# A change to a kernel

A Trainium2 kernel in raw Bass. Each change is traced through the code before it is run; then its result is given, and at the end why.

## The inputs

From the reference program:

~~~python
kernel_name = 'mk_gnn_resnorm_d1_gnn_r8_ec00a8'
~~~

The reference program's inputs, by name, type and shape:

~~~text
x: float32 [6250, 128]
src: int32 [200000]
dst: int32 [200000]
edge_attr_128: float32 [200000, 128]
L0_gnn_Wq: float32 [8, 128, 16]
L0_gnn_Wk: float32 [8, 128, 16]
L0_gnn_Wv: float32 [8, 128, 16]
L0_gnn_Wke: float32 [8, 128, 16]
L0_gnn_Wve: float32 [8, 128, 16]
L0_gnn_gq: float32 [8, 16]
L0_gnn_bq: float32 [8, 16]
L0_gnn_gk: float32 [8, 16]
L0_gnn_bk: float32 [8, 16]
L0_gnn_gv: float32 [8, 16]
L0_gnn_bv: float32 [8, 16]
L0_gnn_gke: float32 [8, 16]
L0_gnn_bke: float32 [8, 16]
L0_gnn_gve: float32 [8, 16]
L0_gnn_bve: float32 [8, 16]
L0_gnn_relk_W: float32 [32, 16]
L0_gnn_relk_b: float32 [16]
L0_gnn_relk_g: float32 [16]
L0_gnn_relk_beta: float32 [16]
L0_gnn_relv_W: float32 [32, 16]
L0_gnn_relv_b: float32 [16]
L0_gnn_relv_g: float32 [16]
L0_gnn_relv_beta: float32 [16]
L0_gnn_z_W: float32 [16, 16]
L0_gnn_z_b: float32 [16]
L0_gnn_z_g: float32 [16]
L0_gnn_z_beta: float32 [16]
~~~

## The kernel

This version passes the check below. Parts that the changes do not touch are left out, as marked.

~~~python
import numpy as np
import concourse.bass as bass
from concourse import mybir
from contextlib import ExitStack
P = 128
N, E, F, H, D = 6250, 200000, 128, 8, 16
C = D - 1
HC = H * C
TILES = 4
GE = TILES * P
GROUPS = -(-E // GE)
KT = -(-E // (P * P))
ROWS = KT * P
KF_P = E // ROWS
FULL_T = E // P
PART_E = E - FULL_T * P
BLOCKS = -(-N // P)
NODES = BLOCKS * P
LAST = N - (BLOCKS - 1) * P
EPS = 1e-5
AW = H * (2 * C + 1)
CHUNKS = P // H
CT = -(-(-(-E // P)) // CHUNKS)
CE = CT * P
PLACES = CHUNKS * CE
BIG = 1.0e30
FAR = 8000
OUT_RANK = 256.0
ZERO_ROW = GROUPS * GE
SUM_ROWS = ZERO_ROW + P + ROWS
QROWS = N + P
BATCH = 3
BE = BATCH * GE
BATCHES = -(-GROUPS // BATCH)
FEAT_PAD = BATCHES * BE - E
NW = 3 * HC + F + 2 * HC
FB = 4
ONES = 0x3F803F80
UNROLL = 12
PEEL = 25
STORE_LAG = 12
CB = P // CHUNKS
CODE_SETS = -(-BLOCKS // CB)
FIRSTS_AT = 385
NSUB = 14
SUB = CE // NSUB
PARTS = [(0, 1), (1, 2), (2, 4), (4, 8), (8, 11), (11, NSUB)]
HALF = KT * P
CHAIN_AT = GROUPS + 3
ROWS_AT = GROUPS + 7
CHAIN_SETS = [(0, 0), (0, 4), (HALF, 0), (HALF, 4), (0, 8), (HALF, 8)]
CHAIN_PARTS = [(0, 8), (8, 12), (12, KT)]
ZG = 1
ALU_MULT, ALU_ADD = mybir.AluOpType.mult, mybir.AluOpType.add
def edge_attention(nc, a, out):
    f32, bf16, i32, u32 = mybir.dt.float32, mybir.dt.bfloat16, mybir.dt.int32, mybir.dt.uint32
    ctx = ExitStack()
    with ctx:
        def sb(name, shape, dt=f32):
            return ctx.enter_context(nc.sbuf_tensor(name, shape, dt))
        def dram(name, shape, dt=f32):
            return nc.dram_tensor(name, shape, dt, kind="Internal").ap()
# ... lines 63 to 73 left out
        banks = ctx.enter_context(nc.psum_tensor("banks", [P, 8, 512], f32))
        bank = [banks[:, i, :] for i in range(8)]
        ident = sb("ident", [P, P])
# ... lines 77 to 87 left out
        degree = sb("degree", [P, BLOCKS])
# ... lines 89 to 92 left out
        def sb_mid(name, shape, dt=f32):
            return mid.enter_context(nc.sbuf_tensor(name, shape, dt))
# ... lines 95 to 103 left out
        def sb_late(name, shape, dt=f32):
            return ctx.enter_context(nc.sbuf_tensor(name, shape, dt, side="right"))
# ... lines 106 to 116 left out
def chain_views(t):
    x = t["x"]
    st = x[:, PARTS[3][0] * SUB:PARTS[3][0] * SUB + 2 * HALF]
    at = PARTS[3][0] * SUB + 2 * HALF + 32
    return x[:, at:at + 2 * HALF], st, x[:, at + 2 * HALF:at + 3 * HALF]
def chain_in(nc, t, units, bank):
    for j, (base, tile) in enumerate(units):
        w = min(P, AW - base // KT)
        last = nc.tensor.transpose(bank[0:w, j * P:(j + 1) * P], t["firsts"][:, tile, base // KT:base // KT + w], t["ident"][:])
    return last
def chain_back(nc, t, tiles, bank):
    _, st_t, _ = chain_views(t)
    for j, tile in enumerate(tiles):
        for half in range(2):
            w = min(P, AW - half * P)
            at = (2 * j + half) * P
            last = nc.tensor.transpose(bank[:, at:at + w], st_t[0:w, half * HALF + tile * P:half * HALF + (tile + 1) * P], t["ident"][0:w, 0:w])
    return last
def chain_scan(v, t, part, half):
    xt_t, st_t, more = chain_views(t)
    w = min(P, AW - half * P)
    lo, hi = CHAIN_PARTS[part][0] * P, CHAIN_PARTS[part][1] * P
    at = half * HALF
    return v.tensor_tensor_scan(out=st_t[0:w, at + lo:at + hi], data0=more[0:w, lo:hi], data1=xt_t[0:w, at + lo:at + hi],
                                initial=st_t[0:w, at + lo - 1:at + lo] if lo else 0.0, op0=ALU_MULT, op1=ALU_ADD)
def chain_copy(sc_, t, tiles, bank):
    got = bank[:, 0:len(tiles) * 2 * P].rearrange("p (k c) -> p k c", c=2 * P)[:, :, 0:AW]
    return sc_.activation(t["firsts"][:, tiles[0]:tiles[-1] + 1, :], got, mybir.ActivationFunctionType.Copy)
class Phase:
    def __init__(self, nc):
        self.nc, self.scope, self.sems = nc, ExitStack(), []
    def sb(self, name, shape, dt=mybir.dt.float32):
        return self.scope.enter_context(self.nc.sbuf_tensor(name, shape, dt))
    def sem(self, name):
        self.sems.append(self.nc.alloc_semaphore(name=name))
        return self.sems[-1]
    def close(self, clear):
        self.scope.close()
        if clear:
            self.nc.clear_and_free_semaphores(clear)
def start(nc, a, t):
    f32, bf16, i32, u32 = mybir.dt.float32, mybir.dt.bfloat16, mybir.dt.int32, mybir.dt.uint32
    ALU, ACT, AX = mybir.AluOpType, mybir.ActivationFunctionType, mybir.AxisListType
    banks, bank, ident, table = t["banks"], t["bank"], t["ident"], t["table"]
    ph = Phase(nc)
    sb, sem = ph.sb, ph.sem
    PAIRS = BLOCKS // 2
    NP = PAIRS + 1
    assert BLOCKS % 2 == 1
    SLOTS = 4
    SETS = -(-BLOCKS // SLOTS)
    PICKS = [(0, 16), (16, 34), (34, BLOCKS)]
    XR = 4
    SETS_AT = 12
    SET_AT = {c: [k for k in range(SETS) if min(9 * k // 8, SETS_AT) == c] for c in range(SETS_AT + 1)}
    LB_AT = SETS_AT
    FEAT_AT, FRESH_AT, KEY_AT = 16, 18, 20
    RANK_AT = 1
    ZEROS_AT = 15
# ... lines 176 to 274 left out
    xb = sb("n_x", [P, XR, 2, F])
    xt = sb("n_xt", [P, 2, 2, F])
    sq = sb("n_sq", [P, 2, 3 * HC])
    var = sb("n_var", [P, 2, 3 * H])
    lnv = sb("n_lnv", [P, 2, 3 * H])
# ... lines 280 to 312 left out
    EDGES, CONSTS, MASKS = 13, 27 + C, 8
    SMALLS = 5 + 2 + 2 + 10 + 3
# ... lines 315 to 322 left out
    def picked(b0, b1):
        w = 2 * KT + 1
        return bank[3 + PICKS.index((b0, b1)) % 2][:, 0:(b1 - b0) * w].rearrange("p (b c) -> p b c", c=w)
    def pair(n):
        if not 0 <= n < NP:
            return None
        return (2 * n, 2, P) if n < PAIRS else (BLOCKS - 1, 1, LAST)
    with nc.allow_non_contiguous_dma(reason="small weight and index layouts"), nc.Block(no_gpsimd_drain=True) as block:
        @block.sync
        def _(sp):
# ... lines 333 to 336 left out
            LOW = 96
# ... lines 338 to 349 left out
            def load_x(n):
                if pair(n):
                    b, nb, rows = pair(n)
                    if n >= XR:
                        sp.wait_ge(s_xt, n - XR + 1)
                    sp.dma_start(xb[0:rows, n % XR, 0:nb, :], a["x"][P * b:P * b + nb * rows, :].rearrange("(b p) f -> p b f", p=rows)).then_inc(s_x[n % XR], 16)
# ... lines 356 to 491 left out
        ALL_MASKS = MASKS + 4
# ... lines 493 to 496 left out
            def link(ins):
                done[0] += 1
                ins.then_inc(s_chain, 1)
                dve.wait_ge(s_chain, done[0])
# ... lines 501 to 564 left out
            def tiles_of(i):
                b0, b1 = PICKS[i]
                dve.wait_ge(s_pick, i + 1)
                link(v.tensor_tensor(out=cmp_t[:, b0:b1, :], in0=n_f[:, b0:b1].unsqueeze(2).to_broadcast([P, b1 - b0, KT]),
                                     in1=picked(b0, b1)[:, :, 0:KT], op=ALU.subtract))
                link(v.tensor_tensor(out=cmp_t[:, b0:b1, :], in0=cmp_t[:, b0:b1, :], in1=picked(b0, b1)[:, :, KT:2 * KT], op=ALU.is_gt))
                link(v.tensor_reduce(out=t_f[:, b0:b1], in_=cmp_t[:, b0:b1, :], axis=AX.X, op=ALU.add))
                link(v.tensor_tensor(out=t_f[:, b0:b1], in0=t_f[:, b0:b1], in1=picked(b0, b1)[:, :, 2 * KT], op=ALU.add))
                v.tensor_copy(out=t_i[:, b0:b1], in_=t_f[:, b0:b1]).then_inc(s_t, 1)
# ... lines 574 to 613 left out
            def count(k):
                nb = min(SLOTS, BLOCKS - SLOTS * k)
                bs = slice(SLOTS * k, SLOTS * k + nb)
                dve.wait_ge(s_hit[k], 16 * nb)
                if k >= 1:
                    dve.wait_ge(s_cnt, k)
                v.tensor_copy(out=w_of[:, bs], in_=hits[:, bs, P]).then_inc(s_wof, 1)
                for i in range(nb):
                    b = SLOTS * k + i
                    last = v.tensor_scalar(out=cmp4[:, i, :], in0=hits[:, b, 0:P], scalar1=n_f[:, b:b + 1], scalar2=0.0, op0=ALU.is_lt, op1=ALU.add,
                                           accum_out=cnt[:, b:b + 1])
                last.then_inc(s_cnt, 1)
# ... lines 626 to 642 left out
                link(v.tensor_tensor(out=t["degree"][:], in0=lb_next[:], in1=lb[:, 0:BLOCKS], op=ALU.subtract))
# ... lines 644 to 653 left out
            def features():
                dve.wait_ge(s_dstx, 1)
                v.tensor_tensor(out=sq_rank, in0=rank[:], in1=rank[:], op=ALU.mult).then_inc(s_sqr, 1)
            def low_features():
                dve.wait_ge(s_f1, 1)
                dve.wait_ge(s_sqr, 1)
                v.tensor_tensor(out=feat[:, 2, :, :], in0=sq_rank, in1=feat[:, 1, :, :], op=ALU.subtract).then_inc(s_f2, 1)
            def fresh_flags():
                v.tensor_scalar(out=flag_b[:, :, 1:P], in0=flag[:, :, 1:P], scalar1=-BIG, scalar2=None, op0=ALU.mult).then_inc(s_fresh, 1)
                v.tensor_scalar(out=flag_b[:, :, 0], in0=linked, scalar1=BIG, scalar2=-BIG, op0=ALU.mult, op1=ALU.add).then_inc(s_fresh, 1)
# ... lines 664 to 852 left out
            def pick(i):
                b0, b1 = PICKS[i]
                for b in range(b0, b1):
                    last = nc.tensor.matmul(picked(b0, b1)[:, b - b0, :], ge[:, b * P:(b + 1) * P], diff[:], start=True, stop=True)
                last.then_inc(s_pick, 1)
# ... lines 858 to 930 left out
def edges(nc, a, t):
    f32, bf16, i32, u32 = mybir.dt.float32, mybir.dt.bfloat16, mybir.dt.int32, mybir.dt.uint32
    ALU, ACT, AX = mybir.AluOpType, mybir.ActivationFunctionType, mybir.AxisListType
    table, banks, ident = t["table"], t["banks"], t["ident"]
    ph = Phase(nc)
    sb, sem = ph.sb, ph.sem
    EA, QR, RR, PR, HR, OR, AG, ZR, WR = 4, 6, 3, 6, 6, 6, 4, 3, 4
# ... lines 938 to 946 left out
    rows = sb("e_rows", [P, RR, TILES, 2 * HC])
# ... lines 948 to 988 left out
    SET_G = P // TILES
    def every(eng, body, last):
        for c in range(PEEL):
            body(c, 0, False)
        turns = (GROUPS - 1 - PEEL) // UNROLL
        with eng.Fori(0, turns) as i:
            for u in range(UNROLL):
                body(PEEL + u, i, True)
        for c in range(PEEL + UNROLL * turns, last):
            body(c, 0, False)
    def use(x, i, ring):
        return (UNROLL // ring) * i + (x // ring + 1)
    def batch(x, i):
        return (UNROLL // BATCH) * i + x // BATCH
    def is_group(x, loop):
        return loop or 0 <= x < GROUPS
    nc.clear_and_free_semaphores(t["sems"])
    passed = {n: nc.alloc_semaphore(name=n) for n in ("firsts_low", "firsts_mid", "firsts_high", "chains_loaded", "chain_T", "chain_T_copied", "chain_summed",
                                                      "chain_back", "chain_back_copied")}
    passed.update({f"x_piece{i}": nc.alloc_semaphore(name=f"x_piece{i}") for i in range(len(PARTS))})
# ... lines 1009 to 1011 left out
    def has_own_bank(x, loop):
        return not loop and x >= GROUPS - 9
    def sums_bank(x, loop, half):
        return banks[:, half, :] if has_own_bank(x, loop) else agg_ps
    def is_batch_end(x, loop):
        return is_group(x, loop) and (x % BATCH == BATCH - 1 or (not loop and x == GROUPS - 1))
    def groups_in(x, loop):
        return BATCH if loop or x % BATCH == BATCH - 1 else x % BATCH + 1
# ... lines 1020 to 1024 left out
            def load_firsts(kk):
                g0, g1 = kk * SET_G, min((kk + 1) * SET_G, GROUPS)
                sp.dma_start(firsts[0:(g1 - g0) * TILES, kk, :], first_rows[g0:g1, 0, :, :]).then_inc(s_fl if kk < 8 else s_fm if kk < KT - 1 else s_fh, 16)
# ... lines 1028 to 1030 left out
            def load_piece(k):
                a0, a1 = PARTS[k]
                b = -(-((CHUNKS - 1) * CE + a1 * SUB) // BE) - 1
                sp.wait_ge(s_qst[b % 2], 16 * (b // 2 + 1))
                sp.wait_ge(s_qst[(b - 1) % 2], 16 * ((b - 1) // 2 + 1))
                sp.dma_start(t["x"][:, a0 * SUB:a1 * SUB], qk_rows[:, a0 * SUB:a1 * SUB]).then_inc(s_x[k], 16)
                sp.dma_start(fresh[:, a0 * SUB:a1 * SUB], flags[:, a0 * SUB:a1 * SUB].unsqueeze(0).to_broadcast([H, CHUNKS, (a1 - a0) * SUB])).then_inc(s_x[k], 16)
# ... lines 1038 to 1119 left out
            def chain_set(kk):
                base, tile = CHAIN_SETS[kk]
                pe.wait_ge(s_fl, 16 * 8)
                if kk >= 4:
                    pe.wait_ge(s_fm, 16 * (KT - 1 - 8))
                if kk == 0:
                    pe.wait_ge(s_ags, 2 * (GROUPS - 9))
                if kk == 1:
                    pe.wait_ge(s_oh, GROUPS)
                if kk >= 2:
                    pe.wait_ge(s_cc, kk - 1)
                chain_in(nc, t, [(base, tile + j) for j in range(4)], banks[:, 6 + kk % 2, :]).then_inc(s_ct, 1)
            def project(x, i, at, out_ps, s_out):
                for j in range(TILES):
                    last = nc.tensor.matmul(out_ps[:, j // 2, (j % 2) * 2 * HC:(j % 2 + 1) * 2 * HC], eat[:, x % 4, j * P:(j + 1) * P],
                                            t["w_edge"][:, at:at + 2 * HC], start=True, stop=True)
                last.then_inc(s_out, 1)
# ... lines 1137 to 1216 left out
            def copy_sums(x, i, loop, half):
                if is_group(x, loop):
                    n, k = UNROLL * i + x, x % AG
                    act.wait_ge(s_agg, 2 * n + half + 1)
                    if half == 0 and (loop or x >= AG):
                        act.wait_ge(s_sst[k], 16 * (use(x, i, AG) - 1))
                    nc.scalar.activation(agg[:, k, 2 * half:2 * half + 2, :].rearrange("p j c -> p (j c)"), sums_bank(x, loop, half)[:, 0:2 * AW], ACT.Copy).then_inc(s_ags, 1)
            def copy_set(kk):
                base, tile = CHAIN_SETS[kk]
                act.wait_ge(s_u, GROUPS)
                act.wait_ge(s_ct, kk + 1)
                nc.scalar.activation(chain_views(t)[0][:, base + tile * P:base + (tile + 4) * P], banks[:, 6 + kk % 2, :], ACT.Copy).then_inc(s_cc, 1)
# ... lines 1229 to 1311 left out
        def _(pool):
            g = nc.gpsimd
            g.iota(thr_i, pattern=[[CE, CHUNKS + 1]], base=0, channel_multiplier=0).then_inc(s_k, 1)
            g.iota(p_i[:, 0:1], pattern=[[0, 1]], base=0, channel_multiplier=1).then_inc(s_k, 1)
            g.iota(c_i, pattern=[[0, CB], [1, CHUNKS]], base=0, channel_multiplier=0).then_inc(s_k, 1)
            g.iota(b_i, pattern=[[1, CB], [0, H]], base=0, channel_multiplier=0).then_inc(s_k, 1)
            g.memset(ocx[:, BLOCKS:, :], 0.0).then_inc(s_k, 1)
            g.memset(firsts[:, KT - 1, :], 0.0).then_inc(s_pad, 1)
            last_node = pool.alloc_register("last_node")
            nodes_less_2 = pool.to_reg(N - 2)
            def gathers(x, i, loop, first):
                if is_group(x, loop):
                    n, k, kb = UNROLL * i + x, x % RR, (x // BATCH) % FB
                    if first == 0:
                        pool.wait_ge(s_ft[kb], 32 * (i + (x // BATCH) // FB + 1))
                        if loop or x >= RR:
                            pool.wait_ge(s_pt, n - RR + 1)
                    pool.reg_add(last_node, nodes_less_2, 1)
                    for j in (first, first + 1):
                        at = (x % BATCH) * TILES + j
                        g.indirect_dma_start(out=rows[:, k, j, :], out_offset=None, in_=table,
                                             in_offset=bass.IndirectOffsetOnAxis(ap=gcol[:, kb, at:at + 1].bitcast(u32), axis=0),
                                             bounds_check=last_node, oob_is_err=True).then_inc(s_ga[k], 16)
            def body(c, i, loop):
                gathers(c - 3, i, loop, 0)
                x = c - 9
                if is_group(x, loop):
                    n = UNROLL * i + x
                    pool.wait_ge(s_qk, n + 1)
                    pool.wait_ge(s_zw, n + 1)
                    if loop or x >= WR:
                        pool.wait_ge(s_h, n - WR + 1)
                    g.tensor_tensor(out=zw[:, x % WR, :, :, 1], in0=hh[:, x % HR, :, :, 2 * C], in1=zw[:, x % WR, :, :, 0], op=ALU.mult).then_inc(s_w2, 1)
                x = c - 8
                if is_group(x, loop):
                    n = UNROLL * i + x
                    pool.wait_ge(s_zr, n + 1)
                    if loop or x >= HR:
                        pool.wait_ge(s_agg, 2 * (n - HR) + 2)
                        pool.wait_ge(s_qkt, batch(x - HR, i) + 1)
                    g.tensor_tensor(out=hh[:, x % HR, :, :, 2 * C], in0=zs[:, x % WR, :, 2 * H:3 * H], in1=zr[:, x % WR, :, 0:H], op=ALU.mult).then_inc(s_qk, 1)
                gathers(c - 3, i, loop, 2)
            every(pool, body, GROUPS + 9)
# ... lines 1355 to 1358 left out
            def link(ins):
                done[0] += 1
                ins.then_inc(s_ch, 1)
                dve.wait_ge(s_ch, done[0])
# ... lines 1363 to 1378 left out
            link(v.tensor_scalar(out=t["nident"][:], in0=ident[:], scalar1=-1.0, scalar2=None, op0=ALU.mult))
# ... lines 1380 to 1451 left out
    ph.close([])
    return ph.sems, passed
def tail(nc, a, t, out):
    f32, bf16, i32, u32 = mybir.dt.float32, mybir.dt.bfloat16, mybir.dt.int32, mybir.dt.uint32
    ALU, ACT, AX = mybir.AluOpType, mybir.ActivationFunctionType, mybir.AxisListType
    ident, rows16, banks, bank = t["ident"], t["rows16"], t["banks"], t["bank"]
    TIL = SUB // P
    HALF_E = SUB // 2
    RS, LR = 4, 2
    NBK, XBR, KEPT, UP, GR = 4, 9, 36, 36, 4
    TURNS = -(-BLOCKS // NBK)
    GROUPS_C = CODE_SETS
    assert HALF_E * 2 == SUB and TIL <= 8 and KEPT % NBK == 0 and UP % NBK == 0 and BLOCKS - KEPT <= KT
    ph = Phase(nc)
    sb, sem = ph.sb, ph.sem
    x, fresh_room = t["x"], t["fresh_room"]
    sb("t_rooms", [P, CE + CE // 2])
    m = sb("t_m", [P, CE + 1])
    fresh = fresh_room[:].bitcast(bf16)
    ratio = sb("t_ratio", [P, RS, SUB])
    lse_sb = sb("t_lse_sb", [P, LR, TIL, P])
    sums = sb("t_sums", [P, KEPT, AW])
    xt_t = chain_views(t)[0]
    firsts, ends, idx, nident, same_c, same_b, cen = (t[k] for k in ("firsts", "ends", "idx", "nident", "same_c", "same_b", "cen"))
    back = firsts
# ... lines 1477 to 1481 left out
    beta_b = sb("t_beta_b", [P, F])
    def sums_of(n):
        b = NBK * n
        return sums[:, b:b + NBK, :] if b < KEPT else firsts[:, b - KEPT:min(b - KEPT + NBK, KT), :]
# ... lines 1486 to 1488 left out
    xb = [fresh_room[:, 10 * P + NBK * P * i:10 * P + NBK * P * (i + 1)].rearrange("p (b f) -> p b f", b=NBK) for i in range(XBR)]
    at = [0]
    def room(*shape):
        n = int(np.prod(shape))
        got = x[:, at[0]:at[0] + n]
        at[0] += n
        return got
    blocks4 = lambda ap: ap.rearrange("p (b f) -> p b f", b=NBK)
    ring = lambda n: [blocks4(room(NBK * P)) for _ in range(n)]
    o = ring(2)
    la = room(TURNS * NBK * H).rearrange("p (n b h) -> p n b h", n=TURNS, h=H)
    zr, zn, yc, agt = ring(2), ring(2), ring(2), ring(2)
    a1, ag, zq, y, yq = (blocks4(room(NBK * P)) for _ in range(5))
    small = lambda: room(NBK * H).rearrange("p (b h) -> p b h", h=H)
    ld = [small() for _ in range(2)]
    lab, lex, lln, l0, lsr, lsf, lse = (small() for _ in range(7))
    var, lnv = [small() for _ in range(2)], small()
    r = [small() for _ in range(2)]
    m1, v1, l1 = (room(NBK) for _ in range(3))
    r1 = [room(NBK) for _ in range(2)]
    assert at[0] <= CE
    passed = t["passed"]
    s_fh, s_ct, s_cc, s_cs, s_cb, s_cbc = (passed[n] for n in ("firsts_high", "chain_T", "chain_T_copied", "chain_summed", "chain_back", "chain_back_copied"))
    s_x = [passed[f"x_piece{i}"] for i in range(len(PARTS))]
    s_pre, s_ch, s_add = sem("tail_pads"), sem("tail_dve_chain"), sem("chain_added")
    s_low = sem("tail_pads_stored")
    s_oct, s_occ = sem("tail_nodes_chunks_T"), sem("tail_nodes_chunks_copied")
    s_m, s_e, s_d, s_xe, s_xd, s_s, s_ln, s_t, s_lc = (sem("run_max"), sem("minus_max"), sem("max_steps"), sem("exp_ready"),
                                                       sem("ratio_ready"), sem("run_sum"), sem("ln_ready"), sem("lse_T"), sem("lse_copied"))
    s_ls = [sem(f"lse_stored{i}") for i in range(LR)]
    s_end, s_tp, s_ab, s_abx, s_sc, s_lns, s_lin, s_lc1, s_bc, s_rep, s_bdl, s_car = (
        sem("ends_ready"), sem("ends_T"), sem("carry_steps"), sem("carry_exp"), sem("carry_sums"), sem("carry_ln"), sem("carry_rows"),
        sem("carry_col"), sem("carry_by_head"), sem("carry_spread"), sem("carry_blocks"), sem("carry_of_nodes"))
    s_sg = [sem(f"sums_gathered{i}") for i in range(GR)]
    s_lg = [sem(f"lse_gathered{i}") for i in range(GR)]
    s_xl = [sem(f"x_loaded{i}") for i in range(XBR)]
    s_bias, s_biasc = sem("biases_spread"), sem("biases_copied")
    s_o = [sem(f"out_stored{i}") for i in range(2)]
    names = ("ld lab lex lln l0 lsr lsf lse a1 a2 ag agt_ps agt z_ps relu zc_ps zq var lnv r zn xb y m1 yc yq v1 l1 r1 o").split()
    s = {n: sem("fin_" + n) for n in names}
    def turn(n):
        if not 0 <= n < TURNS:
            return None
        whole = n < TURNS - 1 or BLOCKS % NBK == 0 and LAST == P
        return (NBK, P) if whole else (BLOCKS - NBK * n, LAST)
    def landed(n):
        return 16 * (NBK * (n // GR) + turn(n)[0])
    def centred(n, rows, nb, part):
        pair = banks[rows, 3:5, :] if n % 2 == 0 else banks[rows, 5:7, :]
        both = pair.rearrange("p k (b s f) -> p k b s f", b=2, s=2)[:, :, :, part, :]
        return both if nb == NBK else both[:, 0, 0:nb, :]
    def centred_block(n, b):
        k = (3 + b // 2) if n % 2 == 0 else (5 + b // 2)
        return bank[k][:, (b % 2) * 2 * F:(b % 2 + 1) * 2 * F]
    assert TURNS * NBK - BLOCKS == 3
    with nc.allow_non_contiguous_dma(reason="rows of 512 bytes"), nc.Block(no_gpsimd_drain=True) as block:
        @block.gpsimd
        def _(pool):
            g = nc.gpsimd
            g.memset(low, -BIG).then_inc(s_pre, 1)
            last_sum = pool.alloc_register("last_sum_row")
            sums_less_2 = pool.to_reg(SUM_ROWS - 2)
            pool.reg_add(last_sum, sums_less_2, 1)
            for k in range(KT):
                pool.wait_ge(s_cbc, k // 2 + 1)
                g.indirect_dma_start(out=t["sums_d"], out_offset=bass.IndirectOffsetOnAxis(ap=t["carry_idx"][:, k:k + 1].bitcast(u32), axis=0),
                                     in_=back[:, k, :], in_offset=None,
                                     bounds_check=last_sum, oob_is_err=True, compute_op=ALU.add).then_inc(s_add, 16)
            pool.wait_ge(s_add, 16 * KT)
            def gather_sums(n):
                if n >= GR:
                    pool.wait_ge(s_sg[n % GR], landed(n - GR))
                for b in range(turn(n)[0]):
                    g.indirect_dma_start(out=sums_of(n)[:, b, :], out_offset=None, in_=t["sums_d"],
                                         in_offset=bass.IndirectOffsetOnAxis(ap=t["sum_idx"][:, NBK * n + b:NBK * n + b + 1].bitcast(u32), axis=0),
                                         bounds_check=last_sum, oob_is_err=True).then_inc(s_sg[n % GR], 16)
            def gather_lse(n):
                if n >= GR:
                    pool.wait_ge(s_lg[n % GR], landed(n - GR))
                for b in range(turn(n)[0]):
                    g.indirect_dma_start(out=la[:, n, b, :], out_offset=None, in_=t["lse_d"],
                                         in_offset=bass.IndirectOffsetOnAxis(ap=idx[:, NBK * n + b:NBK * n + b + 1].bitcast(u32), axis=0),
                                         bounds_check=last_row, oob_is_err=True).then_inc(s_lg[n % GR], 16)
            last_row = pool.alloc_register("last_lse_row")
            rows_less_2 = pool.to_reg(CE * CHUNKS - 2)
            pool.reg_add(last_row, rows_less_2, 1)
            for n in range(UP // NBK):
                gather_sums(n)
            for q in range(LR):
                pool.wait_ge(s_ls[q], 16 * len(range(q, NSUB, LR)))
            for n in range(TURNS):
                gather_lse(n)
                if 3 <= n < 3 + TURNS - UP // NBK:
                    gather_sums(UP // NBK + n - 3)
        @block.sync
        def _(sp):
            rows = t["qk_d"].rearrange("h (c e) -> (h c) e", e=CE)
            sp.wait_ge(s_pre, 1)
            sp.dma_start(t["qk_d"][:, E:PLACES], low).then_inc(s_low, 16)
            for k in (3, 4, 5):
                a0, a1_ = PARTS[k]
                if k == 3:
                    sp.wait_ge(s_cb, 7)
                if k == 4:
                    sp.wait_ge(s_add, 16 * KT)
                if k == 5:
                    sp.wait_ge(s_low, 16)
                sp.dma_start(x[:, a0 * SUB:a1_ * SUB], rows[:, a0 * SUB:a1_ * SUB]).then_inc(s_x[k], 16)
            def load(n):
                if turn(n):
                    nb, rows = turn(n)
                    sp.dma_start(xb[n % XBR][0:rows, 0:nb, :],
                                 a["x"][P * NBK * n:P * NBK * n + nb * rows, :].rearrange("(b p) f -> p b f", p=rows)).then_inc(s_xl[n % XBR], 16)
            for k in range(NSUB):
                sp.wait_ge(s_lc, 2 * (k + 1))
                sp.dma_start(t["lse_d"].rearrange("(e c) h -> e (c h)", c=CHUNKS)[k * SUB:(k + 1) * SUB, :].rearrange("(t p) c -> p t c", p=P), lse_sb[:, k % LR, :, :]).then_inc(s_ls[k % LR], 16)
            sp.wait_ge(s_d, NSUB)
            for n in range(XBR):
                load(n)
            for q in range(LR):
                sp.wait_ge(s_ls[q], 16 * len(range(q, NSUB, LR)))
            for n in range(TURNS):
                nb, rows = turn(n)
                sp.wait_ge(s["o"], n + 1)
                sp.dma_start(out[P * NBK * n:P * NBK * n + nb * rows, :].rearrange("(b p) f -> p b f", p=rows), o[n % 2][0:rows, 0:nb, :]).then_inc(s_o[n % 2], 16)
                load(n + XBR)
            for q in range(2):
                sp.wait_ge(s_o[q], 16 * len(range(q, TURNS, 2)))
        @block.vector
        def _(dve):
            v = nc.vector
            done = [0]
            def link(ins):
                done[0] += 1
                ins.then_inc(s_ch, 1)
                dve.wait_ge(s_ch, done[0])
# ... lines 1625 to 1627 left out
            def run_sum(k):
                lo, hi = k * SUB, (k + 1) * SUB
                dve.wait_ge(s_xe, k + 1)
                dve.wait_ge(s_xd, k + 1)
                if k >= 1:
                    dve.wait_ge(s_s, k)
                v.tensor_tensor_scan(out=x[:, lo:hi], data0=ratio[:, k % RS, :], data1=x[:, lo:hi],
                                     initial=x[:, lo - 1:lo] if k else 0.0, op0=ALU.mult, op1=ALU.add).then_inc(s_s, 1)
            for k in range(NSUB):
                lo, hi = k * SUB, (k + 1) * SUB
# ... lines 1638 to 1640 left out
                if k >= 1:
                    dve.wait_ge(s_m, k)
                v.tensor_tensor_scan(out=m[:, lo + 1:hi + 1], data0=fresh[:, lo:hi], data1=x[:, lo:hi],
                                     initial=m[:, lo:lo + 1] if k else -BIG, op0=ALU.add, op1=ALU.max).then_inc(s_m, 1)
                dve.wait_ge(s_m, k + 1)
                if k >= RS:
                    dve.wait_ge(s_t, k - RS + 1)
# ... lines 1648 to 1668 left out
            v.tensor_tensor(out=ab[:, 0, :], in0=ab[:, 0, :], in1=row[:, 1, :], op=ALU.add).then_inc(s_ab, 1)
            v.tensor_tensor(out=ab[:, 1, :], in0=row[:, 0, :], in1=mc, op=ALU.subtract).then_inc(s_ab, 1)
            run_sum(NSUB - 1)
            dve.wait_ge(s_s, NSUB)
# ... lines 1673 to 1693 left out
            def add_beta(n):
                nb, rows = turn(n)
                dve.wait_ge(s_xl[n % XBR], 16 * (n // XBR + 1))
                v.tensor_tensor(out=xb[n % XBR][0:rows, 0:nb, :], in0=xb[n % XBR][0:rows, 0:nb, :],
                                in1=beta_b[0:rows, :].unsqueeze(1).to_broadcast([rows, nb, F]), op=ALU.add).then_inc(s["xb"], 1)
            for n in range(XBR):
                add_beta(n)
            for c in range(TURNS + 6):
# ... lines 1702 to 1708 left out
                if turn(n):
                    nb, rows = turn(n)
                    rr, bs = slice(0, rows), slice(NBK * n, NBK * n + nb)
                    dve.wait_ge(s["ld"], n + 1)
                    if n >= 1:
                        dve.wait_ge(s["lse"], n)
                    v.scalar_tensor_tensor(out=l0[rr, 0:nb, :], in0=ld[n % 2][rr, 0:nb, :], scalar=0.0, in1=la[rr, n, 0:nb, :],
                                           op0=ALU.max, op1=ALU.add).then_inc(s["l0"], 1)
                n = c - 1
                if turn(n):
                    nb, rows = turn(n)
                    rr = slice(0, rows)
                    dve.wait_ge(s["l0"], n + 1)
                    dve.wait_ge(s["lln"], n + 1)
                    if n >= 1:
                        dve.wait_ge(s["a1"], n)
                        dve.wait_ge(s["a2"], n)
                        dve.wait_ge(s["lsf"], n)
                        dve.wait_ge(s["lse"], n)
                    qb = t["q_beta"][rr, NBK * n:NBK * n + nb, :]
                    v.tensor_tensor(out=lsr[rr, 0:nb, :], in0=l0[rr, 0:nb, :], in1=lln[rr, 0:nb, :], op=ALU.add).then_inc(s["lsr"], 1)
                    dve.wait_ge(s["lsr"], n + 1)
                    v.tensor_tensor(out=lsf[rr, 0:nb, :], in0=lsr[rr, 0:nb, :], in1=qb, op=ALU.add).then_inc(s["lsf"], 1)
                    dve.wait_ge(s["lsf"], n + 1)
                    v.tensor_tensor(out=lse[rr, 0:nb, :], in0=lsf[rr, 0:nb, :], in1=qb, op=ALU.subtract).then_inc(s["lse"], 1)
                n = c
                if turn(n):
                    nb, rows = turn(n)
                    rr, bs = slice(0, rows), slice(NBK * n, NBK * n + nb)
                    dve.wait_ge(s_lg[n % GR], landed(n))
                    if n >= 2:
                        dve.wait_ge(s["l0"], n - 1)
                        dve.wait_ge(s["lab"], n - 1)
                    v.tensor_tensor(out=ld[n % 2][rr, 0:nb, :], in0=bank[7][rr, NBK * H * n:NBK * H * n + nb * H].rearrange("p (b h) -> p b h", h=H),
                                    in1=la[rr, n, 0:nb, :], op=ALU.subtract).then_inc(s["ld"], 1)
                n = c - 3
                if turn(n):
                    nb, rows = turn(n)
                    rr = slice(0, rows)
                    dve.wait_ge(s["zq"], n + 1)
                    if n >= 2:
                        dve.wait_ge(s["lnv"], n - 1)
                    v.tensor_reduce(out=var[n % 2][rr, 0:nb, :], in_=hd(zq[rr, 0:nb, :]), axis=AX.X, op=ALU.add).then_inc(s["var"], 1)
                n = c - 1
                if turn(n):
                    nb, rows = turn(n)
                    rr, bs = slice(0, rows), slice(NBK * n, NBK * n + nb)
                    dve.wait_ge(s["lse"], n + 1)
                    dve.wait_ge(s_sg[n % GR], landed(n))
                    if n >= 1:
                        dve.wait_ge(s["ag"], n)
                    v.tensor_tensor(out=hd(a1[rr, 0:nb, :])[:, :, :, 0:C], in0=he(sums_of(n)[rr, 0:nb, :])[:, :, :, 0:C],
                                    in1=lse[rr, 0:nb, :].unsqueeze(3).to_broadcast([rows, nb, H, C]), op=ALU.mult).then_inc(s["a1"], 1)
                    v.tensor_tensor(out=hd(a1[rr, 0:nb, :])[:, :, :, C], in0=t["degree"][rr, bs].unsqueeze(2).to_broadcast([rows, nb, H]),
                                    in1=lse[rr, 0:nb, :], op=ALU.mult).then_inc(s["a2"], 1)
                n = c - 4
                if turn(n):
                    nb, rows = turn(n)
                    rr = slice(0, rows)
                    dve.wait_ge(s["r"], n + 1)
                    if n >= 2:
                        dve.wait_ge(s["y"], n - 1)
                    whole = nb == NBK
                    out_, r_ = zn[n % 2][rr, 0:nb, :], r[n % 2][rr, 0:nb, :]
                    v.tensor_tensor(out=out_.rearrange("p (k b) (h d) -> p k (b h) d", k=2, d=D) if whole else hd(out_)[:, 0, :, :],
                                    in0=centred(n, rr, nb, 1).rearrange("p k b (h d) -> p k b h d", d=D) if whole else centred(n, rr, nb, 1).rearrange("p b (h d) -> p (b h) d", d=D),
                                    in1=(r_.rearrange("p (k b) h -> p k (b h)", k=2).unsqueeze(3).to_broadcast([rows, 2, 2 * H, D]) if whole
                                         else r_[:, 0, :].unsqueeze(2).to_broadcast([rows, H, D])), op=ALU.mult).then_inc(s["zn"], 1)
                n = c - 1
                if turn(n):
                    nb, rows = turn(n)
                    rr, bs = slice(0, rows), slice(NBK * n, NBK * n + nb)
                    dve.wait_ge(s["a1"], n + 1)
                    dve.wait_ge(s["a2"], n + 1)
                    if n >= 1:
                        dve.wait_ge(s["agt_ps"], n)
                    v.tensor_tensor(out=hd(ag[rr, 0:nb, :]), in0=he(sums_of(n)[rr, 0:nb, :])[:, :, :, C:2 * C + 1], in1=hd(a1[rr, 0:nb, :]), op=ALU.subtract).then_inc(s["ag"], 1)
                n = c - 4
                if turn(n):
                    nb, rows = turn(n)
                    rr = slice(0, rows)
                    dve.wait_ge(s["zn"], n + 1)
                    dve.wait_ge(s["xb"], n + 1)
                    if n >= 1:
                        dve.wait_ge(s["yc"], n)
                    v.tensor_tensor(out=y[rr, 0:nb, :], in0=zn[n % 2][rr, 0:nb, :], in1=xb[n % XBR][rr, 0:nb, :], op=ALU.add).then_inc(s["y"], 1)
                n = c - 5
                if turn(n):
                    nb, rows = turn(n)
                    rr = slice(0, rows)
                    dve.wait_ge(s["yq"], n + 1)
                    if n >= 1:
                        dve.wait_ge(s["l1"], n)
                    v.tensor_reduce(out=v1[rr, 0:nb], in_=yq[rr, 0:nb, :], axis=AX.X, op=ALU.add).then_inc(s["v1"], 1)
                n = c - 4
                if turn(n):
                    nb, rows = turn(n)
                    rr = slice(0, rows)
                    dve.wait_ge(s["y"], n + 1)
                    v.tensor_reduce(out=m1[rr, 0:nb], in_=y[rr, 0:nb, :], axis=AX.X, op=ALU.add).then_inc(s["m1"], 1)
                n = c - 4
                if turn(n):
                    nb, rows = turn(n)
                    rr = slice(0, rows)
                    dve.wait_ge(s["m1"], n + 1)
                    if n >= 2:
                        dve.wait_ge(s["o"], n - 1)
                        dve.wait_ge(s["yq"], n - 1)
                    v.scalar_tensor_tensor(out=yc[n % 2][rr, 0:nb, :], in0=m1[rr, 0:nb].unsqueeze(2).to_broadcast([rows, nb, F]), scalar=-1.0 / F,
                                           in1=y[rr, 0:nb, :], op0=ALU.mult, op1=ALU.add).then_inc(s["yc"], 1)
        @block.scalar
        def _(act):
            flags = t["fresh_d"].rearrange("(c e) -> c e", e=CE)
            def load_fresh(k):
                a0, a1_ = PARTS[k]
                act.dma_start(fresh[:, a0 * SUB:a1_ * SUB], flags[:, a0 * SUB:a1_ * SUB].unsqueeze(0).to_broadcast([H, CHUNKS, (a1_ - a0) * SUB])).then_inc(s_x[k], 16)
            sc_ = nc.scalar
            for kk in (4, 5):
# ... lines 1827 to 1839 left out
            def ln_of(k):
                act.wait_ge(s_s, k + 1)
                sc_.activation(ratio[:, k % RS, :], x[:, k * SUB:(k + 1) * SUB], ACT.Ln).then_inc(s_ln, 1)
            def copy_lse(k):
                act.wait_ge(s_t, k + 1)
                if k == 0:
                    act.wait_ge(s_low, 16)
                if k >= LR:
                    act.wait_ge(s_ls[k % LR], 16 * (k // LR))
                by_place = lambda ap: ap.rearrange("p t (c h) -> p t c h", h=H)
                by_head = lambda ap: ap.rearrange("p (t h c) -> p t c h", h=H, c=CHUNKS)
                sc_.activation(by_place(lse_sb[:, k % LR, 0:4, :]), by_head(bank[4][:, 0:4 * P]), ACT.Copy).then_inc(s_lc, 1)
                sc_.activation(by_place(lse_sb[:, k % LR, 4:TIL, :]), by_head(bank[5][:, 0:(TIL - 4) * P]), ACT.Copy).then_inc(s_lc, 1)
            for k in range(NSUB):
                lo, hi = k * SUB, (k + 1) * SUB
                if k in (4, 6):
                    load_fresh(4 if k == 4 else 5)
                act.wait_ge(s_e, k + 1)
                sc_.activation(x[:, lo:hi].rearrange("p (b e) -> p b e", b=2), banks[:, 2 * (k % 2):2 * (k % 2) + 2, 0:HALF_E], ACT.Exp).then_inc(s_xe, 1)
                act.wait_ge(s_d, k + 1)
                sc_.activation(ratio[:, k % RS, :], ratio[:, k % RS, :], ACT.Exp).then_inc(s_xd, 1)
                if k >= 2:
                    ln_of(k - 2)
                if k >= 3:
                    copy_lse(k - 3)
            act.wait_ge(s_ab, 2)
# ... lines 1866 to 1873 left out
            for c in range(TURNS + 6):
                n = c - 4
                if turn(n):
                    nb, rows = turn(n)
                    rr = slice(0, rows)
                    act.wait_ge(s["var"], n + 1)
                    if n >= 1:
                        act.wait_ge(s["r"], n)
                    sc_.activation(lnv[rr, 0:nb, :], var[n % 2][rr, 0:nb, :], ACT.Ln, bias=t["eps_c"][rr, 0:1], scale=1.0 / D).then_inc(s["lnv"], 1)
                n = c - 4
                if turn(n):
                    nb, rows = turn(n)
                    rr = slice(0, rows)
                    act.wait_ge(s["lnv"], n + 1)
                    if n >= 2:
                        act.wait_ge(s["zn"], n - 1)
                    sc_.activation(r[n % 2][rr, 0:nb, :], lnv[rr, 0:nb, :], ACT.Exp, scale=-0.5).then_inc(s["r"], 1)
                n = c - 6
                if turn(n):
                    nb, rows = turn(n)
                    rr = slice(0, rows)
                    act.wait_ge(s["v1"], n + 1)
                    if n >= 1:
                        act.wait_ge(s["r1"], n)
                    sc_.activation(l1[rr, 0:nb], v1[rr, 0:nb], ACT.Ln, bias=t["eps_c"][rr, 0:1], scale=1.0 / F).then_inc(s["l1"], 1)
                    act.wait_ge(s["l1"], n + 1)
                    if n >= 2:
                        act.wait_ge(s["o"], n - 1)
                    sc_.activation(r1[n % 2][rr, 0:nb], l1[rr, 0:nb], ACT.Exp, scale=-0.5).then_inc(s["r1"], 1)
                n = c - 2
                if turn(n):
                    nb, rows = turn(n)
                    rr = slice(0, rows)
                    act.wait_ge(s["z_ps"], n + 1)
                    if n >= 2:
                        act.wait_ge(s["zc_ps"], n - 1)
                    sc_.activation(zr[n % 2][:, 0:nb, rr], bank[1 + n % 2][:, 0:nb * rows].rearrange("p (b n) -> p b n", n=rows),
                                   ACT.Relu, bias=zb_col[:, 0:1], scale=1.0).then_inc(s["relu"], 1)
                n = c - 6
                if turn(n):
                    nb, rows = turn(n)
                    rr = slice(0, rows)
                    act.wait_ge(s["r1"], n + 1)
                    if n >= 2:
                        act.wait_ge(s_o[n % 2], 16 * (n // 2))
# ... lines 1919 to 1922 left out
                if turn(n):
                    nb, rows = turn(n)
                    rr = slice(0, rows)
                    act.wait_ge(s["ld"], n + 1)
                    if n >= 1:
                        act.wait_ge(s["lex"], n)
                    sc_.activation(lab[rr, 0:nb, :], ld[n % 2][rr, 0:nb, :], ACT.Abs).then_inc(s["lab"], 1)
                n = c
                if turn(n):
                    nb, rows = turn(n)
                    rr = slice(0, rows)
                    act.wait_ge(s["lab"], n + 1)
                    if n >= 1:
                        act.wait_ge(s["lln"], n)
                    sc_.activation(lex[rr, 0:nb, :], lab[rr, 0:nb, :], ACT.Exp, scale=-1.0).then_inc(s["lex"], 1)
                n = c
# ... lines 1939 to 1963 left out
                if turn(n):
# ... lines 1965 to 1967 left out
                    if n >= 1:
                        act.wait_ge(s["v1"], n)
                    sc_.activation(yq[rr, 0:nb, :], yc[n % 2][rr, 0:nb, :], ACT.Square).then_inc(s["yq"], 1)
        @block.tensor
        def _(pe):
# ... lines 1973 to 1983 left out
            def lse_rows(k):
                pe.wait_ge(s_ln, k + 1)
                if k >= 1:
                    pe.wait_ge(s_lc, 2 * k)
                else:
                    pe.wait_ge(s_occ, 2)
                for j in range(TIL):
                    at_ = bank[4][:, j * P:(j + 1) * P] if j < 4 else bank[5][:, (j - 4) * P:(j - 3) * P]
                    nc.tensor.matmul(at_, ratio[:, k % RS, j * P:(j + 1) * P], ident[:], start=True, stop=False)
                    last = nc.tensor.matmul(at_, m[:, 1 + k * SUB + j * P:1 + k * SUB + (j + 1) * P], ident[:], start=False, stop=True)
                last.then_inc(s_t, 1)
            pe.wait_ge(s_fh, 16)
            chain_in(nc, t, [(0, KT - 1), (HALF, KT - 1)], bank[6]).then_inc(s_ct, 1)
            for k in range(NSUB):
                lo, hi = k * SUB, (k + 1) * SUB
                pe.wait_ge(s_m, k + 1)
                if k >= 2:
                    pe.wait_ge(s_xe, k - 1)
# ... lines 2002 to 2015 left out
            nc.tensor.transpose(bank[7][0:1, 0:P], ends[:, 0:1], ident[:])
            nc.tensor.transpose(bank[7][0:1, P:2 * P], ends[:, 1:2], ident[:]).then_inc(s_tp, 1)
            lse_rows(NSUB - 3)
            lse_rows(NSUB - 2)
            pe.wait_ge(s_end, 2)
            pe.wait_ge(s_ab, 2)
            nc.tensor.transpose(bank[7][0:1, 2 * P:3 * P], ends[:, 2:3], ident[:]).then_inc(s_tp, 1)
            lse_rows(NSUB - 1)
            pe.wait_ge(s_lin, 1)
# ... lines 2025 to 2033 left out
            for c in range(TURNS + 2):
                n = c - 2
                if turn(n):
                    nb, rows = turn(n)
                    rr = slice(0, rows)
                    pe.wait_ge(s["relu"], n + 1)
                    if n >= 2:
                        pe.wait_ge(s["zn"], n - 1)
                    for b in range(nb):
                        last = nc.tensor.matmul(centred_block(n, b)[rr, :], zr[n % 2][:, b, rr], cen[:].rearrange("p s h d -> p (s h d)"), start=True, stop=True)
                    last.then_inc(s["zc_ps"], 1)
                n = c - 1
                if turn(n):
                    nb, rows = turn(n)
                    rr = slice(0, rows)
                    pe.wait_ge(s["ag"], n + 1)
                    if n >= 1:
                        pe.wait_ge(s["agt"], n)
                    for b in range(nb):
                        last = nc.tensor.transpose(bank[0][:, b * P:b * P + rows], ag[rr, b, :], ident[rr, rr])
                    last.then_inc(s["agt_ps"], 1)
                n = c - 1
                if turn(n):
                    nb, rows = turn(n)
                    rr = slice(0, rows)
                    pe.wait_ge(s["agt"], n + 1)
                    if n >= 2:
                        pe.wait_ge(s["relu"], n - 1)
                    nc.tensor.matmul(bank[1 + n % 2][:, 0:nb * rows], t["zfold"][:], agt[n % 2][:, 0:nb, rr], start=True, stop=True).then_inc(s["z_ps"], 1)
    ph.close(t["sems"] + ph.sems)
_WEIGHTS = ["Wq", "Wk", "Wv", "Wke", "Wve", "gq", "bq", "gk", "bk", "gv", "bv", "gke", "bke", "gve", "bve",
            "relk_W", "relk_b", "relk_g", "relk_beta", "relv_W", "relv_b", "relv_g", "relv_beta", "z_W", "z_b", "z_g", "z_beta"]
def kernel(**inputs):
# ... lines 2067 to 2072 left out
    for short, name in names.items():
        arr = np.ascontiguousarray(inputs[name])
        arrays["in_" + short] = arr
        aps[short] = nc.dram_tensor("in_" + short, arr.shape, mybir.dt.from_np(arr.dtype), kind="ExternalInput").ap()
    out = nc.dram_tensor("out_0", (N, F), mybir.dt.float32, kind="ExternalOutput").ap()
# ... lines 2078 to 2081 left out
~~~

## The check

Each version is built for the chip and then run in the instruction-level simulator with its race detector on. The run must end, and the outputs must be finite and agree with the reference within bounds. A version can fail by a data race, a semaphore race, a deadlock, NaN or inf, wrong values, a read of memory that it has not written, or a refusal by the build. The simulator fills memory that was never written with NaN and refuses most reads of bytes that still belong to an earlier tile.

## Change 1, to the kernel above

~~~diff
--- before.py
+++ after.py
@@ -1458,10 +1458,10 @@
     TIL = SUB // P
     HALF_E = SUB // 2
     RS, LR = 4, 2
-    NBK, XBR, KEPT, UP, GR = 4, 9, 36, 36, 4
+    NBK, XBR, KEPT, GR = 4, 9, 36, 4
     TURNS = -(-BLOCKS // NBK)
     GROUPS_C = CODE_SETS
-    assert HALF_E * 2 == SUB and TIL <= 8 and KEPT % NBK == 0 and UP % NBK == 0 and BLOCKS - KEPT <= KT
+    assert HALF_E * 2 == SUB and TIL <= 8 and KEPT % NBK == 0 and BLOCKS - KEPT <= KT
     ph = Phase(nc)
     sb, sem = ph.sb, ph.sem
     x, fresh_room = t["x"], t["fresh_room"]
@@ -1498,7 +1498,8 @@
     o = ring(2)
     la = room(TURNS * NBK * H).rearrange("p (n b h) -> p n b h", n=TURNS, h=H)
     zr, zn, yc, agt = ring(2), ring(2), ring(2), ring(2)
-    a1, ag, zq, y, yq = (blocks4(room(NBK * P)) for _ in range(5))
+    a1 = ring(2)
+    zq, y, yq = (blocks4(room(NBK * P)) for _ in range(3))
     small = lambda: room(NBK * H).rearrange("p (b h) -> p b h", h=H)
     ld = [small() for _ in range(2)]
     lab, lex, lln, l0, lsr, lsf, lse = (small() for _ in range(7))
@@ -1524,7 +1525,7 @@
     s_xl = [sem(f"x_loaded{i}") for i in range(XBR)]
     s_bias, s_biasc = sem("biases_spread"), sem("biases_copied")
     s_o = [sem(f"out_stored{i}") for i in range(2)]
-    names = ("ld lab lex lln l0 lsr lsf lse a1 a2 ag agt_ps agt z_ps relu zc_ps zq var lnv r zn xb y m1 yc yq v1 l1 r1 o").split()
+    names = ("ld lab lex lln l0 lsr lsf lse a1 a2 agt_ps agt z_ps relu zc_ps zq var lnv r zn xb y m1 yc yq v1 l1 r1 o").split()
     s = {n: sem("fin_" + n) for n in names}
     def turn(n):
         if not 0 <= n < TURNS:
@@ -1572,14 +1573,12 @@
             last_row = pool.alloc_register("last_lse_row")
             rows_less_2 = pool.to_reg(CE * CHUNKS - 2)
             pool.reg_add(last_row, rows_less_2, 1)
-            for n in range(UP // NBK):
+            for n in range(TURNS):
                 gather_sums(n)
             for q in range(LR):
                 pool.wait_ge(s_ls[q], 16 * len(range(q, NSUB, LR)))
             for n in range(TURNS):
                 gather_lse(n)
-                if 3 <= n < 3 + TURNS - UP // NBK:
-                    gather_sums(UP // NBK + n - 3)
         @block.sync
         def _(sp):
             rows = t["qk_d"].rearrange("h (c e) -> (h c) e", e=CE)
@@ -1590,8 +1589,9 @@
                 if k == 3:
                     sp.wait_ge(s_cb, 7)
                 if k == 4:
+                    sp.wait_ge(s_add, 16 * 6)
+                if k == 5:
                     sp.wait_ge(s_add, 16 * KT)
-                if k == 5:
                     sp.wait_ge(s_low, 16)
                 sp.dma_start(x[:, a0 * SUB:a1_ * SUB], rows[:, a0 * SUB:a1_ * SUB]).then_inc(s_x[k], 16)
             def load(n):
@@ -1755,11 +1755,11 @@
                     rr, bs = slice(0, rows), slice(NBK * n, NBK * n + nb)
                     dve.wait_ge(s["lse"], n + 1)
                     dve.wait_ge(s_sg[n % GR], landed(n))
-                    if n >= 1:
-                        dve.wait_ge(s["ag"], n)
-                    v.tensor_tensor(out=hd(a1[rr, 0:nb, :])[:, :, :, 0:C], in0=he(sums_of(n)[rr, 0:nb, :])[:, :, :, 0:C],
+                    if n >= 2:
+                        dve.wait_ge(s["agt_ps"], n - 1)
+                    v.tensor_tensor(out=hd(a1[n % 2][rr, 0:nb, :])[:, :, :, 0:C], in0=he(sums_of(n)[rr, 0:nb, :])[:, :, :, 0:C],
                                     in1=lse[rr, 0:nb, :].unsqueeze(3).to_broadcast([rows, nb, H, C]), op=ALU.mult).then_inc(s["a1"], 1)
-                    v.tensor_tensor(out=hd(a1[rr, 0:nb, :])[:, :, :, C], in0=t["degree"][rr, bs].unsqueeze(2).to_broadcast([rows, nb, H]),
+                    v.tensor_tensor(out=hd(a1[n % 2][rr, 0:nb, :])[:, :, :, C], in0=t["degree"][rr, bs].unsqueeze(2).to_broadcast([rows, nb, H]),
                                     in1=lse[rr, 0:nb, :], op=ALU.mult).then_inc(s["a2"], 1)
                 n = c - 4
                 if turn(n):
@@ -1774,15 +1774,6 @@
                                     in0=centred(n, rr, nb, 1).rearrange("p k b (h d) -> p k b h d", d=D) if whole else centred(n, rr, nb, 1).rearrange("p b (h d) -> p (b h) d", d=D),
                                     in1=(r_.rearrange("p (k b) h -> p k (b h)", k=2).unsqueeze(3).to_broadcast([rows, 2, 2 * H, D]) if whole
                                          else r_[:, 0, :].unsqueeze(2).to_broadcast([rows, H, D])), op=ALU.mult).then_inc(s["zn"], 1)
-                n = c - 1
-                if turn(n):
-                    nb, rows = turn(n)
-                    rr, bs = slice(0, rows), slice(NBK * n, NBK * n + nb)
-                    dve.wait_ge(s["a1"], n + 1)
-                    dve.wait_ge(s["a2"], n + 1)
-                    if n >= 1:
-                        dve.wait_ge(s["agt_ps"], n)
-                    v.tensor_tensor(out=hd(ag[rr, 0:nb, :]), in0=he(sums_of(n)[rr, 0:nb, :])[:, :, :, C:2 * C + 1], in1=hd(a1[rr, 0:nb, :]), op=ALU.subtract).then_inc(s["ag"], 1)
                 n = c - 4
                 if turn(n):
                     nb, rows = turn(n)
@@ -1852,8 +1843,8 @@
                 sc_.activation(by_place(lse_sb[:, k % LR, 4:TIL, :]), by_head(bank[5][:, 0:(TIL - 4) * P]), ACT.Copy).then_inc(s_lc, 1)
             for k in range(NSUB):
                 lo, hi = k * SUB, (k + 1) * SUB
-                if k in (4, 6):
-                    load_fresh(4 if k == 4 else 5)
+                if k in (3, 6):
+                    load_fresh(4 if k == 3 else 5)
                 act.wait_ge(s_e, k + 1)
                 sc_.activation(x[:, lo:hi].rearrange("p (b e) -> p b e", b=2), banks[:, 2 * (k % 2):2 * (k % 2) + 2, 0:HALF_E], ACT.Exp).then_inc(s_xe, 1)
                 act.wait_ge(s_d, k + 1)
@@ -2046,11 +2037,15 @@
                 if turn(n):
                     nb, rows = turn(n)
                     rr = slice(0, rows)
-                    pe.wait_ge(s["ag"], n + 1)
                     if n >= 1:
                         pe.wait_ge(s["agt"], n)
+                    pe.wait_ge(s_sg[n % GR], landed(n))
+                    pe.wait_ge(s["a1"], n + 1)
+                    pe.wait_ge(s["a2"], n + 1)
                     for b in range(nb):
-                        last = nc.tensor.transpose(bank[0][:, b * P:b * P + rows], ag[rr, b, :], ident[rr, rr])
+                        own = sums_of(n)[rr, b, :].rearrange("p (h e) -> p h e", h=H)[:, :, C:2 * C + 1]
+                        nc.tensor.matmul(bank[0][:, b * P:b * P + rows], own, ident[rr, rr], start=True, stop=False)
+                        last = nc.tensor.matmul(bank[0][:, b * P:b * P + rows], a1[n % 2][rr, b, :], nident[rr, rr], start=False, stop=True)
                     last.then_inc(s["agt_ps"], 1)
                 n = c - 1
                 if turn(n):
~~~

### Trace

1. The hunks, in order.
 - Constants: `UP` and its assert term go.
 - Rooms: `a1 = ring(2)`. `ag` goes, `zq, y, yq` stay.
 - Names: semaphore `fin_ag` goes.
 - Pool: all `TURNS` calls of `gather_sums` precede the wait on `s_ls`. Touches `sums`, `firsts`, `s_sg`.
 - Sync: piece 4 waits `s_add` at 96. Piece 5 waits 16*KT and `s_low`.
 - Vector: `a1[n % 2]`, guarded by `agt_ps` at n - 1. The `ag` subtraction goes.
 - Scalar: `load_fresh(4)` moves from k = 4 to k = 3.
 - Tensor: each transpose becomes two matmuls into bank 0, with `s_sg`, `a1`, `a2` waits.

2. Constants. BLOCKS = 49, TURNS = 13, LAST = 106, KT = 13. CE = 98*128 = 12544 and SUB = 896. The rooms were five blocks of 512 columns before. They are now 2 + 3 = 5, so `at[0] <= CE` sees the same total.

3. Do the early gathers overwrite live data? Turns 0 to 8 go to `sums` as before. Turn 9 goes to `firsts[:, 0:4, :]`, turn 12 to `firsts[:, 12:13, :]`, inside KT = 13. The same tensor, as `back`, is the source of the scatter-adds. Pool stands at `pool.wait_ge(s_add, 16 * KT)` = 208 first, the sum of all 13 DMAs, so all of them have ended. The tail `chain_in` read of tile 12 comes before the scan and copy that the last adds need through `s_cbc` = 7. The gathers also read `sums_d` only after all the adds. This closes by the 208 wait.

4. Are the `s_sg` counts sound? `s_sg[0]` serves turns 0, 4, 8 and 12, giving 64, 128, 192 and 208. `landed(12)` = 16*(12 + 1) = 208, and turn 4 is issued only after `landed(0)` = 64. At each threshold only the turn concerned is in flight on that semaphore. The new wait on PE uses the same thresholds. No mixing arises, because `pool.wait_ge(s_sg[n % GR], landed(n - GR))` still stands for the moved calls.

5. Is the two-slot `a1` safe? At n = 0 and 1 slots 0 and 1 are fresh. At n = 2, DVE waits `agt_ps` >= 1, which is the completion of turn 0's last matmul. The Trainium skill (the TensorE page) states that matmuls complete in program order, so every read of slot 0 is over. At n = 12 it waits 11, turn 10, same slot. The removed block carried waits on `a1`, `a2` and `agt_ps`. The first two now stand on PE. `lse` is rewritten only after `a1` and `a2` reach n, so it did not depend on `ag`.

6. Are the new matmuls legal and right? `own` is [rows, 8, 16], 128 columns with contraction over rows. `ident[rr, rr]` is rows by rows, so the output is [128, rows]. The second adds `a1.T @ nident`, that is minus a1 transposed. `nident` is written in `edges` as -1.0 times `ident`. All operands are fp32 in SBUF, the output PSUM. Each block opens with `start=True` and closes with `stop=True` before block b + 1 clears bits, and no earlier block accumulates again. Rows 106 in turn 12 start at partition 0. Who writes `own`? The gathers, covered by the wait on `landed(n)`. Bank 0 is reused after `pe.wait_ge(s["agt"], n)`. The Scalar or Vector reader of bank 0 is in left-out lines. Values are own minus a1, as before.

7. Does piece 4 overwrite a live chain view? Piece 3 is columns 3584 to 7168, piece 4 is 7168 to 9856, piece 5 is 9856 to 12544. `st` is 3584 to 6912, `xt` 6944 to 10272, `more` 10272 to 11936. Piece 4 covers part of `xt`, which `chain_scan` reads. Threshold 96, by the `s_cbc` waits of the first six adds alone, shows only `s_cbc` >= 3, tiles 4 and 5, and those copies need only scan part 0. But the same sequencer has already passed `sp.wait_ge(s_cb, 7)` for piece 3. Seven transposes back need all scans, so `xt` and `more` are done with. The memory side closes there.

8. What does the 96 wait mean as a semaphore wait? Pool issues 13 DMAs that all end in `.then_inc(s_add, 16)`. DMA k waits only `s_cbc` >= k // 2 + 1: k = 0 and 1 need 1, k = 4 and 5 need 3, k = 6 and 7 need 4, k = 12 needs 7. No wait on `s_add` lies between them. By the time piece 4's wait is reached, `s_cb` is 7, so the last Scalar copy can follow at once and DMAs 6 to 12 may be issued while 0 to 5 are still in flight. The skill's DMA page says that two DMAs through one queue are not ordered in completion, and that a shared semaphore lets a later DMA's engine increments fill an earlier one's count. So 96 can be met by, for example, five of the first six plus DMA 6, or by fractions of many. The old value, 208, was the full total and could be met in one way only.

9. Does something else order the increments? `s_cbc` comes from Scalar copies, which depend on `s_cb` and the scans. The printed lines give no dependence on an add having landed. Copy 4 is the gate of DMA 6. `chain_copy` of later tiles writes other tiles of `firsts`, so it has no need of earlier adds. Some lines around the copies (1827 to 1839) are left out. Other shared DMA streams here have full-total waits or ring semaphores: `s_fl`, `s_fm` and `s_fh` are split, and `s_ls`, `s_lg` and `s_sg` are rings. The new wait is a partial threshold over up to 13 unordered increments.

10. Is `load_fresh(4)` earlier harmful? It writes bf16 columns 7168 to 9856, float columns 3584 to 4928 of `fresh_room`. The `xb` loads there come only after `s_d` = NSUB. It shares `s_x[4]` with the Sync load, and those two DMAs make 32. The consumer's wait is in left-out lines. Moving it by one sub-block takes away only the waits of k = 3 on this queue, which concern `x` and `ratio`, not `fresh`.

11. Weighing. The matmul rewrite, the slots, the gathers and the memory of piece 4 all close. What stays open is `sp.wait_ge(s_add, 16 * 6)`: it can be satisfied by increments of different scatter-adds, with nothing ordering them. It would not change values, since `s_cb` = 7 protects the bytes, but the race detector looks at the semaphore itself. The forecast is a semaphore race on `chain_added`.

Verdict before the run: it fails with a semaphore race (chance of passing: 22 in 100).

### Result

The version was refused by the build.

~~~text
AssertionError: matmul: the stationary operand (lhsT) lowers to [[8928, 128], [31, 8], [1, 16]], which must be a [K, M] pattern with exactly one free dimension (got 3 dims including the partition dim); slice or rearrange lhsT so its free dims merge (the compiler back end: "RHS AP can only have one free dimension")
  line 2073, in kernel: edge_attention(nc, aps, out)
  line 114, in edge_attention: tail(nc, a, dict(late, sems=sems + list(passed.values()), passed=passed, qk_d=qk_d, lse_d=lse_d, sums_d=sums_d, banks=banks, bank=bank, ident=ident,
  line 1962, in tail: @block.tensor
  line 2047, in _: nc.tensor.matmul(bank[0][:, b * P:b * P + rows], own, ident[rr, rr], start=True, stop=False)
~~~

## Trying a fix

The build refuses the first of the two new matmuls: its `lhsT`, `own`, lowers to `[[8928, 128], [31, 8], [1, 16]]`. A head occupies 2 * C + 1 = 31 columns and `own` takes 16, so the 8 heads never merge into one free dimension. Step 6 counted 128 columns but not the dimensions. Replacing the transpose of dense `ag` set this off. `a1[n % 2][rr, b, :]` is dense. A repair can pack these columns before PE reads them; splitting by head would start outputs at partitions such as 16. Pool can pack them into a two-slot ring after its gathers, keeping the subtraction in the matmul pair. Separately, step 8's fault at `sp.wait_ge(s_add, 16 * 6)` is still there: DMA 6 is ordered neither after the wait nor after the six counted adds. A Pool wait at 96 before DMA 6 orders it.

~~~diff
--- before.py
+++ after.py
@@ -1508,4 +1508,5 @@
     m1, v1, l1 = (room(NBK) for _ in range(3))
     r1 = [room(NBK) for _ in range(2)]
+    own = ring(2)
     assert at[0] <= CE
     passed = t["passed"]
@@ -1526,5 +1527,5 @@
     s_bias, s_biasc = sem("biases_spread"), sem("biases_copied")
     s_o = [sem(f"out_stored{i}") for i in range(2)]
-    names = ("ld lab lex lln l0 lsr lsf lse a1 a2 agt_ps agt z_ps relu zc_ps zq var lnv r zn xb y m1 yc yq v1 l1 r1 o").split()
+    names = ("ld lab lex lln l0 lsr lsf lse a1 a2 own agt_ps agt z_ps relu zc_ps zq var lnv r zn xb y m1 yc yq v1 l1 r1 o").split()
     s = {n: sem("fin_" + n) for n in names}
     def turn(n):
@@ -1552,4 +1553,6 @@
             pool.reg_add(last_sum, sums_less_2, 1)
             for k in range(KT):
+                if k == 6:
+                    pool.wait_ge(s_add, 16 * 6)
                 pool.wait_ge(s_cbc, k // 2 + 1)
                 g.indirect_dma_start(out=t["sums_d"], out_offset=bass.IndirectOffsetOnAxis(ap=t["carry_idx"][:, k:k + 1].bitcast(u32), axis=0),
@@ -1580,4 +1583,11 @@
             for n in range(TURNS):
                 gather_lse(n)
+            for n in range(TURNS):
+                nb, rows = turn(n)
+                pool.wait_ge(s_sg[n % GR], landed(n))
+                if n >= 2:
+                    pool.wait_ge(s["agt_ps"], n - 1)
+                g.tensor_copy(out=own[n % 2][0:rows, 0:nb, :].rearrange("p b (h d) -> p b h d", d=D),
+                              in_=sums_of(n)[0:rows, 0:nb, :].rearrange("p b (h e) -> p b h e", h=H)[:, :, :, C:2 * C + 1]).then_inc(s["own"], 1)
         @block.sync
         def _(sp):
@@ -2040,10 +2050,9 @@
                     if n >= 1:
                         pe.wait_ge(s["agt"], n)
-                    pe.wait_ge(s_sg[n % GR], landed(n))
+                    pe.wait_ge(s["own"], n + 1)
                     pe.wait_ge(s["a1"], n + 1)
                     pe.wait_ge(s["a2"], n + 1)
                     for b in range(nb):
-                        own = sums_of(n)[rr, b, :].rearrange("p (h e) -> p h e", h=H)[:, :, C:2 * C + 1]
-                        nc.tensor.matmul(bank[0][:, b * P:b * P + rows], own, ident[rr, rr], start=True, stop=False)
+                        nc.tensor.matmul(bank[0][:, b * P:b * P + rows], own[n % 2][rr, b, :], ident[rr, rr], start=True, stop=False)
                         last = nc.tensor.matmul(bank[0][:, b * P:b * P + rows], a1[n % 2][rr, b, :], nident[rr, rr], start=False, stop=True)
                     last.then_inc(s["agt_ps"], 1)
~~~

Both stationary operands are now dense, and the Pool wait orders adds 6 to 12 after the 96 counted increments. The ring raises the rooms from 8564 to 9588 columns, below 12544, and `fin_own` takes the place of `fin_ag`. Copy n waits for turn n - 2's matmuls, whose gathers are already issued, so no cycle forms. The remaining risks are left-out uses of the new columns of `x` and the earlier `load_fresh(4)`. Chance of passing: 77 in 100.

The patched version passed the check.

The run confirms the packed operand and the whole patch; it was not run on a chip. No run tested the Pool wait alone, so the semaphore race stays unproven. The patch cures the refusal and keeps the subtraction on Tensor. It gives up the overlap of adds 6 to 12 with adds 0 to 5, and packing starts only after every `gather_lse` call.

## Why change 1 failed

The message carries the rule that decides the case: a stationary operand must be a `[K, M]` pattern with exactly one free dimension. With an inner step of 1, as here, two dims merge only when the outer step equals the length of the inner run, and here the head pitch exceeds that run. Before the change the Vector subtraction took the gapped slice as an elementwise input and wrote dense `ag`, which Tensor then transposed.

The partial count on `s_add` falls under another rule. Among equal DMA increments, such as those on `s_add`, one that a wait did not count is safe only when it is ordered after the wait or after the increments that the wait counted. The kernel before the change waited there for the full total, which leaves no uncounted increment.

On a chip. The build refuses this version, so no program exists and nothing reaches a chip.

The trace in hindsight. Step 6 went wrong. It asked whether the new matmuls are legal, listed `own` as [rows, 8, 16], and took that for 128 columns without forming the strides. `C = D - 1` and `AW` were printed and give the head pitch. The other stationary operand, `a1[n % 2][rr, b, :]`, is one dense row, which the step did not contrast. Step 11 carried the error on when it said that the matmul rewrite closes, so the verdict named a semaphore race instead of a refusal by the build. Step 10 is inexact too, with no bearing on the result: the waits of k = 3 concern more than `x` and `ratio`, since `copy_lse(0)` waits there on `s_t` and on `s_low`, the store of the pads.

Steps 8 and 9 named a second suspicion, the partial threshold of `sp.wait_ge(s_add, 16 * 6)`. The build stopped first, so it was not run. The patched version keeps that threshold, but Pool waits for the same count before it issues DMA 6, so the later increments come after the counted ones.

To carry over. When a change hands a sliced or rearranged view directly to a matmul as lhsT, write out its [step, count] pairs and check that the free dims merge into one. A correct element count does not show it.
